# A change to a kernel

A Trainium2 kernel in Tile. Each change is traced through the code before it is run; then its result is given, and at the end why.

## The inputs

The reference program's inputs, by name, type and shape:

~~~text
x: float32 [32, 128, 512]
cond_1024: float32 [32, 512]
L0_cond_ln_g: float32 [512]
L0_cond_ln_b: float32 [512]
L0_cond_Wg: float32 [512, 512]
L0_cond_bg: float32 [512]
L0_cond_Wb: float32 [512, 512]
L0_cond_bb: float32 [512]
L0_cond_Wqkv: float32 [1536, 512]
L0_cond_bqkv: float32 [1536]
L0_cond_Wp: float32 [512, 512]
L0_cond_bp: float32 [512]
L0_cond_W1: float32 [2048, 512]
L0_cond_b1: float32 [2048]
L0_cond_W2: float32 [512, 2048]
L0_cond_b2: float32 [512]
L1_cond_norm1_w: float32 [512]
L1_cond_film1_w: float32 [512, 1024]
L1_cond_film1_b: float32 [1024]
L1_cond_q_w: float32 [512, 512]
L1_cond_q_b: float32 [512]
L1_cond_k_w: float32 [512, 512]
L1_cond_k_b: float32 [512]
L1_cond_v_w: float32 [512, 512]
L1_cond_v_b: float32 [512]
L1_cond_proj_w: float32 [512, 512]
L1_cond_proj_b: float32 [512]
L1_cond_norm2_w: float32 [512]
L1_cond_film2_w: float32 [512, 1024]
L1_cond_film2_b: float32 [1024]
L1_cond_mlp_w1: float32 [512, 2048]
L1_cond_mlp_b1: float32 [2048]
L1_cond_mlp_w2: float32 [2048, 512]
L1_cond_mlp_b2: float32 [512]
~~~

## The kernel

This version passes the check below. Parts that the changes do not touch are left out, as marked.

~~~python
from contextlib import ExitStack
import concourse.bass as bass
import concourse.tile as tile
from concourse import mybir
from concourse.bass import ts
from concourse.masks import make_identity
from concourse._compat import with_exitstack
FP = mybir.dt.float32
FR = mybir.dt.float32r
U16 = mybir.dt.uint16
AF = mybir.ActivationFunctionType
ALU = mybir.AluOpType
AX = mybir.AxisListType
B, N, D = 32, 128, 512
P = 128
KC = D // P
HEADS, HD = 16, 32
F = 4 * D
FC = F // P
G = 4
NG = B // G
EPS_LN = 1e-5
EPS_RMS = 1e-6
ISD = float(D) ** -0.5
C_BQ0, C_BK0, C_BV0, C_BK1, C_BV1, C_B1 = range(0, 24, 4)
NCOLS = C_B1 + FC
(R_BG, R_LNG, R_LNB, R_BB, R_SC1, R_SH1, R_N1, R_SC2, R_SH2, R_N2,
 R_BP0, R_BP1, R_B2, R_BQ1) = range(14)
PARTS = ((0, 0), (0, 1), (1, 0))
@with_exitstack
def cond_seq_kernel(ctx: ExitStack, tc, x, condT, wcond, w0, w1, wk1, wm1, wm2, cols, rows, out):
    nc = tc.nc
    ctx.enter_context(nc.allow_non_contiguous_dma(reason="broadcast rows"))
    const = ctx.enter_context(tc.tile_pool(name="const", bufs=1))
    big = ctx.enter_context(tc.tile_pool(name="big", bufs=19))
    dp = ctx.enter_context(tc.tile_pool(name="dp", bufs=6))
    pp = ctx.enter_context(tc.tile_pool(name="pp", bufs=8))
    lp = ctx.enter_context(tc.tile_pool(name="lp", bufs=7))
    sm = ctx.enter_context(tc.tile_pool(name="sm", bufs=4))
    dram = ctx.enter_context(tc.tile_pool(name="dram", bufs=1, space=bass.MemoryType.DRAM))
    ps_mm = ctx.enter_context(tc.tile_pool(name="ps_mm", bufs=2, space=bass.MemoryType.PSUM))
    ps_s = ctx.enter_context(tc.tile_pool(name="ps_s", bufs=2, space=bass.MemoryType.PSUM))
    ps_e = ctx.enter_context(tc.tile_pool(name="ps_e", bufs=4, space=bass.MemoryType.PSUM))
    def mm_tile(name):
        return ps_mm.tile([P, D], FP, tag="mm", name=name)
    def s_tile(name):
        return ps_s.tile([P, D], FP, tag="s", name=name)
    def e_bank(name):
        return ps_e.tile([P, D], FP, tag="e", name=name)
    def w_tile(name, dt=FR, shape=(P, KC, D)):
        return big.tile(list(shape), dt, tag="w", name=name)
    def d_tile(name, dt=FR, shape=(P, 2, D)):
        return dp.tile(list(shape), dt, tag="d", name=name)
    def p_tile(name, dt=FP, shape=(P, D)):
        return pp.tile(list(shape), dt, tag="p", name=name)
    def l_tile(name, dt=FP, shape=(P, D)):
        return lp.tile(list(shape), dt, tag="l", name=name)
    def r_tile(name):
        return const.tile([P, D], FP, tag="row", bufs=3, name=name)
    def chunks(t, n=KC):
        return t.rearrange("p (c f) -> p c f", c=n)
    def load(t, src, by=None):
        (by or nc.sync).dma_start(out=t, in_=src)
        return t
    def row_of(r, n=P, make=p_tile):
        t = make(f"row{r}")
        load(t[:n], rows[r].partition_broadcast(n))
        return t
    ident = const.tile([P, P], FP, name="ident")
    make_identity(nc, ident)
    nc.scalar.preload_act_table_set("natural_log_exp_and_others")
    neghalf = const.tile([P, 1], FP, name="neghalf")
    nc.gpsimd.memset(neghalf, -0.5)
    ones = const.tile([P, P], FP, name="ones")
    nc.gpsimd.memset(ones, 1.0)
    col = load(const.tile([P, NCOLS], FP, name="col"), cols)
    cT = load(const.tile([P, KC, B], FP, name="cT"), condT)
    pick = const.tile([P, G], FP, name="pick")
    over = const.tile([P, P], FR, name="over")
    nc.vector.tensor_copy(over, ones)
    rootd = const.tile([P, HD], FP, name="rootd")
    nc.vector.memset(rootd, float(D) ** 0.5)
    nmx = const.tile([P, 4, 32], FP, name="nmx")
    nc.gpsimd.memset(nmx, 0.0)
    def split_sb(pair, sl, src, eng=None):
        hi, lo = (t[sl] for t in pair)
        nc.vector.tensor_copy(hi, src)
        (eng or nc.gpsimd).tensor_tensor(lo, src, hi.bitcast(FP), ALU.subtract)
    def split_ps(pair, sl, ps):
        hi, lo = (t[sl] for t in pair)
        nc.scalar.copy(hi, ps)
        nc.vector.tensor_tensor(lo, ps, hi.bitcast(FP), ALU.subtract)
    def w_pair(name):
        return w_tile(f"{name}h"), w_tile(f"{name}l")
    def d_pair(name):
        t = d_tile(name)
        return t[:, 0], t[:, 1]
    def load_split(name, src):
        pair = w_pair(name)
        for k in range(KC):
            st = load(p_tile(f"{name}s{k}"), src[:, k])
            split_sb(pair, (slice(None), k), st, nc.vector if k % 2 else nc.gpsimd)
        return pair
    def split_w(pair, raw, k, eng, copy=None):
        hi, lo = (t[:, k] for t in pair)
        (copy or nc.scalar.copy)(hi, raw[:, k])
        eng.tensor_tensor(lo, raw[:, k], hi.bitcast(FP), ALU.subtract)
    def sub(pair, *sl):
        return tuple(t[(slice(None), *sl)] for t in pair)
    def mm3(make, terms, done=None):
        calls = [(a[pa], b[pb]) for a, b in terms for pa, pb in PARTS]
        n = len(calls)
        st = {}
        def call(j):
            if j == 0:
                st["ps"] = make()
            nc.tensor.matmul(st["ps"], *calls[j], start=(j == 0), stop=(j == n - 1))
            if j == n - 1 and done:
                done(st["ps"])
        return [lambda j=j: call(j) for j in range(n)]
    def blocks(stream, n):
        def block(j):
            for call in stream[j : j + n]:
                call()
        return [lambda j=j: block(j) for j in range(0, len(stream), n)]
    def run(*streams):
        order = sorted(
            ((j + 0.5) / len(s), i, j) for i, s in enumerate(streams) for j in range(len(s))
        )
        for _, i, j in order:
            streams[i][j]()
    mod = dram.tile([B, 2, D], FP, name="mod")
    NM = KC * 2 * B
    mod0 = const.tile([P, NM], FP, name="mod0")
    later = {}
    def by_features(dst, tiles):
        ps = s_tile("pscT")
        n = 2 * B // len(tiles)
        for c in range(KC):
            for j, a in enumerate(tiles):
                o = 2 * B * c + n * j
                nc.tensor.transpose(ps[:, o : o + n], a[:n, ts(c, P)], ident[:n, :n])
        nc.scalar.copy(dst, ps[:, :NM])
    def cond_l0(wc, rows4, sel4):
        ps, psg = mm_tile("psc"), mm_tile("pscg")
# ... lines 146 to 153 left out
        for k in range(KC):
            for j, q in enumerate((0, 96)):
                nc.tensor.matmul(
                    ps[q : q + B], cT[:, k, :], wc[k // 2][:, 2 * j + k % 2],
                    start=False, stop=(k == KC - 1),
                )
        nc.scalar.copy(b, ps[96 : 96 + B])
        nc.vector.tensor_tensor(a, ps[:B], lng, ALU.mult)
        nc.vector.tensor_tensor(lnb, ps[:B], lnb, ALU.mult)
        nc.vector.tensor_tensor(b, b, lnb, ALU.add)
        for j, t in enumerate((a, b)):
            nc.sync.dma_start(out=mod[:, j], in_=t)
        yield
    def cond_w(j):
        return load(w_tile(f"wc{j}", FP), wcond[:, j])
    def cond_layer(i, r_sc, r_sh, r_n):
        ws = [cond_w(2 + 2 * i + j) for j in range(2)]
        a = p_tile(f"ca{i}")
        for j, r in enumerate((r_sc, r_sh)):
            load(a[32 * j : 32 * j + 32], rows[r].partition_broadcast(32))
        n = row_of(r_n, B)[:B]
        def work():
            ps = mm_tile(f"psc{i}")
            for k in range(KC):
                for j in range(2):
                    nc.tensor.matmul(
                        ps[32 * j : 32 * j + 32], cT[:, k, :], ws[j][:, k],
                        start=(k == 0), stop=(k == KC - 1),
                    )
            nc.vector.tensor_tensor(a[: 2 * B], ps[: 2 * B], a[: 2 * B], ALU.add)
            nc.vector.scalar_tensor_tensor(a[:B], a[:B], 1.0, n, ALU.add, ALU.mult)
            if i == 0:
                w, sums = l_tile("scw"), sm.tile([P, 1], FP, tag="v", name="shw")
                nc.vector.tensor_tensor(w[:B], a[:B], wu[:B], ALU.mult)
                nc.vector.scalar_tensor_tensor(
                    w[B : 2 * B], a[B : 2 * B], 1.0, wu[B : 2 * B], ALU.mult, ALU.mult,
                    accum_out=sums[B : 2 * B],
                )
                nc.sync.dma_start(out=scw, in_=w[:B])
                nc.sync.dma_start(out=shw, in_=sums[B : 2 * B])
                load(later["shw"], shw.rearrange("b o -> (b o)").partition_broadcast(P))
            later[i] = a
        return work
    scw = dram.tile([B, D], FP, name="scw")
    shw = dram.tile([B, 1], FP, name="shw")
    later["shw"] = const.tile([P, B], FP, name="shwt")
    def mod_rows(b):
        t = d_tile(f"mod_{b}", FP)
        load(
            t.rearrange("p a d -> p (a d)"),
            mod[b].rearrange("a d -> (a d)").partition_broadcast(P),
        )
        return t[:, 0], t[:, 1]
    xs = [[x[ts(b, P), :] for b in range(B)]]
    for n in range(2):
        xs.append([dram.tile([P, D], FP, name=f"xs{n}_{b}") for b in range(B)])
    def load_x(layer, b, tag="x"):
        return load(l_tile(f"{tag}{layer}_{b}"), xs[layer][b])
    def stats_of(name, t, kind):
        st = sm.tile([P, 6], FP, tag="st", name=f"st{name}")
        nc.vector.bn_stats(st, t)
        mv = sm.tile([P, 2], FP, tag="mv", name=f"mv{name}")
        nc.vector.bn_aggr(mv, st)
        v = sm.tile([P, 1], FP, tag="v", name=f"v{name}")
# ... lines 218 to 224 left out
        r = sm.tile([P, 1], FP, tag="r", name=f"r{name}")
        nc.gpsimd.tensor_tensor(r, v, neghalf, ALU.pow)
        return mv[:, 0:1], r
    hs = {}
    def group_tiles(layer, b):
        g, i = divmod(b, G)
        name = f"n{layer}_{b}"
        if i == 0:
            hs[layer, g] = w_pair(name), w_tile(f"{name}f", FP) if layer else None
        return hs[layer, g]
    class Prep:
        def __init__(self, b):
            self.b, self.name = b, f"n0_{b}"
            self.X = load_x(0, b)
        def stats(self):
            self.m, self.r = stats_of(self.name, self.X, "ln")
        def norm(self):
            X = self.X
            nc.vector.tensor_scalar(X, X, self.m, self.r, ALU.subtract, ALU.mult)
        def turn(self):
            b = self.b
            ps = s_tile(f"pst{self.name}")
            for c in range(KC):
                nc.tensor.transpose(ps[:, ts(c, P)], self.X[:, ts(c, P)], ident)
            dst = self.dst = p_tile(f"h{self.name}", FP, (P, KC, P))
            for c in range(KC):
                q = 2 * B * c + b
# ... lines 252 to 260 left out
        def parts(self):
            pair, _ = group_tiles(0, self.b)
            hi, lo = (t[:, :, ts(self.b % G, P)] for t in pair)
            nc.scalar.copy(hi, self.dst)
            nc.vector.tensor_tensor(lo, self.dst, hi.bitcast(FP), ALU.subtract)
        def rest(self):
            self.turn()
            self.parts()
    class Turned:
        def __init__(self, layer, b):
            self.layer, self.b, self.name = layer, b, f"n{layer}_{b}"
            self.X = load_x(layer, b)
            if layer == 1:
                if b % G == 0:
                    us1[b // G] = sm.tile([P, G], FP, tag="us", name=f"us{self.name}")
        def stats(self):
            self.m, self.r = stats_of(self.name, self.X, "rms" if self.layer else "ln")
        def norm(self):
            X, m, r = self.X, self.m, self.r
            if self.layer:
                nc.vector.tensor_scalar(X, X, r, None, ALU.mult)
            else:
                nc.vector.tensor_scalar(X, X, m, r, ALU.subtract, ALU.mult)
            if self.layer == 1:
                g, i = divmod(self.b, G)
                nc.vector.tensor_tensor(
                    us1[g][:, i : i + 1], us0[:, self.b : self.b + 1], r, ALU.mult
                )
        def halves(self):
            X = self.X
            t = d_tile(f"t{self.name}", FP)
            self.a, self.t = t[:, 0], t[:, 1]
            halves = self.a.bitcast(U16)
            nc.scalar.copy(
                halves.rearrange("p (e d) -> p e d", e=2),
                X.bitcast(U16).rearrange("p (d e) -> p e d", e=2),
            )
            nc.sync.dma_start_transpose(
                out=self.t.bitcast(U16).rearrange("p (k f) -> p k f", f=P), in_=halves
            )
        def merge(self):
            nc.vector.tensor_copy(
                self.a.bitcast(U16).rearrange("p (f e) -> p e f", e=2),
                self.t.bitcast(U16).rearrange("p (e f) -> p e f", e=2),
            )
        def rest(self):
            layer, b = self.layer, self.b
            dst, m, o = chunks(self.t), mod0, 0
            sl = (slice(None), slice(None), ts(b % G, P))
            if layer < 2:
                self.pair, full = group_tiles(layer, b)
            if layer:
                m, o = later["mods"], NM * (layer - 1)
            if layer == 1:
                dst = full[sl]
            for c in range(KC):
                q = o + 2 * B * c + b
                nc.scalar.activation(
                    dst[:, c], self.a[:, ts(c, P)], AF.Identity,
                    bias=m[:, q + B : q + B + 1], scale=m[:, q : q + 1],
                )
            if layer == 2:
                nc.sync.dma_start(out=hTd[b], in_=dst)
                return
            self.hi, self.lo = (t[sl] for t in self.pair)
            self.dst = dst
            nc.scalar.copy(self.hi, dst)
        def low(self, eng=None):
            if self.layer < 2:
                (eng or (nc.gpsimd if self.layer else nc.vector)).tensor_tensor(
                    self.lo, self.dst, self.hi.bitcast(FP), ALU.subtract
                )
    class Pipeline:
        LOAD, START, LAST = -2, ((6, "merge"), (1, "norm"), (0, "stats")), ((6, "rest"), (1, "halves"), (7, "low"))
        def __init__(self, begins):
            self.begins, self.made = begins, {}
        def at(self, slot, steps):
            for behind, step in steps:
                t = slot - behind
                if t in self.made:
                    getattr(self.made[t], step)()
        def start(self, slot):
            if slot - self.LOAD in self.begins:
                self.made[slot - self.LOAD] = self.begins[slot - self.LOAD]()
            self.at(slot, self.START)
        def end(self, slot):
            self.at(slot, self.LAST)
    us1 = {}
    us0 = const.tile([P, B], FP, name="us0")
    xr = {b: dram.tile([P, D], FP, name=f"xr{b}") for b in range(B - G, B)}
# ... lines 351 to 355 left out
    def weighted(name, w, o):
        acc = p_tile(name)
        nc.vector.tensor_scalar(acc, w[0], col[:, o : o + 1], None, ALU.mult)
        for k in range(1, KC):
            nc.vector.scalar_tensor_tensor(
                acc, w[k], col[:, o + k : o + k + 1], acc, ALU.mult, ALU.add
            )
        return acc
    def over_rows(name, acc):
        ps = mm_tile(name)
        nc.tensor.matmul(ps, ones, acc, start=True, stop=True)
        return ps
    def l0_row(got):
        acc, bp = got
        nc.vector.scalar_tensor_tensor(
            row0, over_rows("psrow0", acc), ISD, bp, ALU.mult, ALU.add
        )
    def values0(b):
        g, i = divmod(b, G)
        hT = hs[0, g][0]
        def done(ps):
            if i == 0:
                vs[g] = w_tile(f"v{g}", FP)
            nc.scalar.copy(vs[g][:, i], ps)
        return mm3(
            lambda: mm_tile(f"psv{b}"),
            [(sub(hT, k, ts(i, P)), sub(W0["v"], k)) for k in range(KC)],
            done,
        )
    def qk0(s):
        g, c = divmod(s, KC)
        hT = hs[0, g][0]
        qk[s] = d_tile(f"qk{s}", FP)
        streams = []
        for a, (nm, bias) in enumerate((("q", C_BQ0), ("k", C_BK0))):
            def done(ps, a=a, bias=bias):
                nc.scalar.activation(
                    qk[s][:, a], ps, AF.Identity, bias=col[:, bias + c : bias + c + 1], scale=1.0
                )
            streams.append(mm3(
                lambda nm=nm: mm_tile(f"ps{nm}{s}"),
                [(sub(W0[nm], k, ts(c, P)), sub(hT, k)) for k in range(KC)],
                done,
            ))
        return streams
    def energies(s):
        banks = [e_bank(f"pse{s}_{r}") for r in range(4)]
        q, k = qk[s][:, 0], qk[s][:, 1]
        def call(i, r):
            nc.tensor.matmul(
                banks[r][:, ts(i, P)],
                q[32 * r : 32 * r + 32, ts(i, P)],
                k[32 * r : 32 * r + 32, ts(i, P)],
                start=True, stop=True,
            )
        run([lambda i=i, r=r: call(i, r) for i in range(G) for r in range(4)])
        t = nmx
        nm = sm.tile([P, 4, G], FP, tag="nm", name=f"nm{s}")
        for r in range(4):
            nc.vector.tensor_reduce(nm[:, r], chunks(banks[r]), AX.X, ALU.max, negate=True)
        nc.vector.tensor_copy(t[:, :, :G].bitcast(FR), nm)
        nc.vector.tensor_tensor(t[:, :, G : 2 * G], nm, t[:, :, :G], ALU.subtract)
    def maxima(s):
        ps = e_bank(f"psm{s}")[:, :P]
        nc.tensor.transpose(ps, nmx.rearrange("p r j -> p (r j)"), ident)
        mT[s] = ps
    def spread_maxima(s):
        t = sm.tile([P, G, P], FR, tag="mT", name=f"mT{s}", bufs=1)
        nc.vector.tensor_tensor(
            t, mT[s][:, None, :].to_broadcast([P, G, P]),
            pick[:, :, None].to_broadcast([P, G, P]), ALU.mult,
        )
        mT[s] = t.rearrange("p i q -> p (i q)")
    def exponentials(s):
        banks = [e_bank(f"pst{s}_{r}") for r in range(4)]
        q, k = qk[s][:, 0], qk[s][:, 1]
        for r in range(4):
            rr = slice(32 * r, 32 * r + 32)
            nc.tensor.matmul(banks[r], over[rr], mT[s][rr], start=True, stop=False)
        for i in range(G):
            for r in range(4):
                rr = slice(32 * r, 32 * r + 32)
                nc.tensor.matmul(
                    banks[r][:, ts(i, P)], k[rr, ts(i, P)], q[rr, ts(i, P)],
                    start=False, stop=(i == G - 1),
                )
        es[s] = []
        for r in range(4):
            e = p_tile(f"e{s}_{r}")
            nc.scalar.activation(e, banks[r], AF.Exp)
            es[s].append(e)
    def heads_out(s):
        g, c = divmod(s, KC)
        e, v = es.pop(s), vs[g]
        if c == 0:
            os_[g] = w_pair(f"o{g}")
        pso, pss = s_tile(f"pso{s}"), s_tile(f"pss{s}")
        for i in range(G):
            for r in range(4):
                rr = slice(32 * r, 32 * r + 32)
                nc.tensor.matmul(
                    pso[rr, ts(i, P)], v[:, i, 32 * (4 * c + r) : 32 * (4 * c + r) + 32],
                    e[r][:, ts(i, P)], start=True, stop=True,
                )
        for r in range(4):
            nc.tensor.matmul(
                pss[32 * r : 32 * r + 32], rootd, e[r], start=True, stop=True
            )
        w = p_tile(f"rs{s}")
        nc.scalar.activation(w, pss, AF.Ln)
        nc.scalar.activation(w, w, AF.Exp, scale=-1.0)
        nc.vector.tensor_tensor(pss, pss, w, ALU.mult)
        nc.vector.tensor_tensor(w, pso, w, ALU.mult)
        nc.vector.scalar_tensor_tensor(w, pss, 2.0, w, ALU.subtract, ALU.mult, reverse0=True)
        hi, lo = (t[:, c] for t in os_[g])
        nc.scalar.copy(hi, w)
        nc.gpsimd.tensor_tensor(lo, w, hi.bitcast(FP), ALU.subtract)
    class End:
        def __init__(self, b, late=False):
            self.b = b
            self.X = load_x(0, b, "xe")
            if not late:
                self.more()
        def more(self):
            b = self.b
            self.sc, self.sh = mod_rows(b)
        def bias(self):
            nc.gpsimd.tensor_tensor(self.X, self.X, row0, ALU.add)
        def stream(self):
            g, i = divmod(self.b, G)
            def done(ps):
                self.ps = ps
            return mm3(
                lambda: mm_tile(f"psp{self.b}"),
                [(sub(os_[g], k, ts(i, P)), sub(W0["p"], k)) for k in range(KC)],
                done,
            )
        def add(self):
            nc.vector.tensor_tensor(self.X, self.ps, self.X, ALU.add)
        def put_off(self):
            self.held = dram.tile([P, D], FP, name=f"held{self.b}")
            nc.sync.dma_start(out=self.held, in_=self.X)
        def take_up(self):
            self.X = load(l_tile(f"xl{self.b}"), self.held)
            self.more()
        def first(self, eng=None):
            X = self.X
            m, self.r = stats_of(f"e{self.b}", X, "ln")
            self.t = p_tile(f"te{self.b}")
            nc.vector.scalar_tensor_tensor(self.t, X, m, self.sc, ALU.subtract, ALU.mult)
            (eng or nc.gpsimd).tensor_tensor(X, X, self.sh, ALU.add)
        def second(self):
            X = self.X
            nc.vector.scalar_tensor_tensor(X, self.t, self.r, X, ALU.mult, ALU.add)
            nc.sync.dma_start(out=xs[1][self.b], in_=X)
        def sums(self):
            b = self.b
            self.w = load(p_tile(f"scw{b}"), scw[b].partition_broadcast(P))
        def third(self):
            X, b = self.X, self.b
            nc.vector.scalar_tensor_tensor(
                self.w, X, 1.0, self.w, ALU.mult, ALU.mult, accum_out=us0[:, b : b + 1]
            )
            if b in xr:
                nc.gpsimd.tensor_tensor(self.w, X, row1, ALU.add)
                nc.sync.dma_start(out=xr[b], in_=self.w)
    cq = const.tile([P, KC], FP, name="cq")
    W1 = {}
    def l1_wu(acc):
        nc.scalar.copy(wu, over_rows("pswu", acc))
    w1d = [dram.tile([P, KC, D], FP, name=f"w1dm{q}") for q in "hl"]
    def l1_m(a, bb):
        banks = [e_bank(f"psm{c}") for c in range(KC)]
        st = {}
        def call(k, c):
            nc.tensor.matmul(
                banks[c], a[k][:, ts(c, P)], bb[k], start=(k == 0), stop=(k == KC - 1)
            )
        def done(c):
            pair = d_pair(f"w1m{c}")
            split_ps(pair, (slice(None),), banks[c])
            for t, q in zip(pair, w1d):
                nc.sync.dma_start(out=q[:, c], in_=t.bitcast(FP))
        return [lambda k=k, c=c: call(k, c) for k in range(KC) for c in range(KC)], done
    def l1_load():
        W1["m"] = w_pair("w1m")
        for t, q in zip(W1["m"], w1d):
            load(t.bitcast(FP), q)
    def l1_vp(a, bb, c):
        if c == 0:
            W1["vp"] = w_pair("w1vp")
        ps = mm_tile(f"psvp{c}")
        for k in range(KC):
            nc.tensor.matmul(ps, a[:, k], bb[k], start=(k == 0), stop=(k == KC - 1))
        split_ps(W1["vp"], (slice(None), c), ps)
    def l1_cq(c):
        w, bq = load(p_tile(f"wk{c}"), wk1[:, c]), row_of(R_BQ1)
        def work():
            nc.vector.scalar_tensor_tensor(
                w, w, 1.0, bq, ALU.mult, ALU.mult, accum_out=cq[:, c : c + 1]
            )
        return work
    def l1_row(got):
        acc, bp = got
        nc.vector.tensor_tensor(row1, over_rows("psrow1", acc), bp, ALU.add)
    Ts, V1, S1 = {}, {}, {}
    def keys1(g):
        hT = hs[1, g][0]
        Ts[g] = w_tile(f"T{g}", FP)
        calls = []
        for c in range(KC):
            def done(ps, c=c):
                nc.scalar.activation(
                    Ts[g][:, c], ps, AF.Identity, bias=cq[:, c : c + 1], scale=1.0
                )
            calls.append(mm3(
                lambda c=c: (e_bank if g or c else mm_tile)(f"psT{g}_{c}"),
                [(sub(W1["m"], k, ts(c, P)), sub(hT, k)) for k in range(KC)],
                done,
            ))
        return calls
    def values1(g):
        hT = hs[1, g][0]
        calls = []
        for i in range(G):
            def done(ps, i=i):
                if i % 2 == 0:
                    V1[g, "t"] = w_tile(f"V{g}_{i}", FR, (P, 2, 2, D))
                t = V1[g, "t"]
                V1[g, i] = t[:, i % 2, 0], t[:, i % 2, 1]
                split_ps(V1[g, i], (slice(None),), ps)
            calls.append(mm3(
                lambda i=i: mm_tile(f"psV{g}_{i}"),
                [(sub(hT, k, ts(i, P)), sub(W1["vp"], k)) for k in range(KC)],
                done,
            ))
        return calls
    def scores1(g):
        full = hs[1, g][1]
        ps = e_bank(f"pss{g}")
        S1[g] = ps
        def call(i, c):
            nc.tensor.matmul(
                ps[:, ts(i, P)], Ts[g][:, c, ts(i, P)], full[:, c, ts(i, P)],
                start=(c == 0), stop=(c == KC - 1),
            )
        return [lambda i=i, c=c: call(i, c) for i in range(G) for c in range(KC)]
    def softmax1(g):
        ps, us = S1[g], us1[g]
        nc.gpsimd.tensor_tensor(us, us, later["shw"][:, ts(g, G)], ALU.add)
        nm = sm.tile([P, G], FP, tag="nm", name=f"nm1_{g}")
        nc.vector.tensor_reduce(nm, chunks(ps), AX.X, ALU.max)
        nc.vector.tensor_tensor(nm, nm, us, ALU.add)
        nc.vector.tensor_tensor(nm, us, nm, ALU.subtract)
        nc.vector.tensor_scalar(nm, nm, ISD, None, ALU.mult)
        total = sm.tile([P, G], FP, tag="total", name=f"total1_{g}")
        e = p_tile(f"e1_{g}")
        for i in range(G):
            nc.scalar.activation(
# ... lines 615 to 618 left out
    def divided1(g):
        e, total = S1[g]
        inv = sm.tile([P, G], FP, tag="inv", name=f"inv1_{g}")
        nc.vector.reciprocal(inv, total)
        nc.vector.tensor_tensor(
            chunks(e), chunks(e), inv[:, :, None].to_broadcast([P, G, P]), ALU.mult
        )
        S1[g] = e
    def turn1(g):
        e = S1[g]
        pst = s_tile(f"psaT{g}")
        for i in range(G):
            nc.tensor.transpose(pst[:, ts(i, P)], e[:, ts(i, P)], ident)
        aT = d_pair(f"aT{g}")
        split_ps(aT, (slice(None),), pst)
        S1[g] = aT
    class Out:
        def __init__(self, b):
            self.b = b
            self.X = load(l_tile(f"xe1_{b}"), xr.get(b, xs[1][b]))
        def bias(self):
            if self.b not in xr:
                nc.gpsimd.tensor_tensor(self.X, self.X, row1, ALU.add)
        def stream(self):
            X = self.X
            g, i = divmod(self.b, G)
            def done(ps):
                nc.vector.tensor_tensor(X, ps, X, ALU.add)
                nc.sync.dma_start(out=xs[2][self.b], in_=X)
            return mm3(
                lambda: e_bank(f"pso1_{self.b}"), [(sub(S1[g], ts(i, P)), V1[g, i])], done
            )
    NA, FH, NP = 7, FC // 2, NG // 2
    C_A11, C_A12, C_S2, C_S3, C_A22, C_S1, C_S4 = range(NA)
    ad = dram.tile([FH, 2, P, NA * 2 * P], FP, name="ad")
    hTd = [dram.tile([P, KC, P], FP, name=f"hTd{b}") for b in range(B)]
    w2d = [dram.tile([P, KC, D], FP, name=f"w2d{q}") for q in range(4)]
    wb, At, Bt, ud = {}, {}, {}, {}
    class Weights:
        SLOTS = ((C_A11, 0), (C_A12, 1), (C_A22, 3), (C_S1, 3), (C_S3, 2), (C_S2, 0), (C_S4, 1))
        SUMS = {
            1: ((3, 2, 3, ALU.add),),
            2: ((2, 0, 2, ALU.subtract), (0, 3, 0, ALU.subtract)),
            3: ((1, 1, 0, ALU.subtract),),
        }
        TURNS = ((0, 1), (2,), (3,), (4, 5), (6,))
        def __init__(self, n):
            self.n = n
            self.q, self.k = divmod(n, 2)
            self.t = w_tile(f"wm{n}", FP)
            for j in range(2):
                load(self.t[:, 2 * j : 2 * j + 2], wm1[:, self.q + 2 * j, self.k :: 2])
        def heads(self, j):
            self.his = []
            for u in self.TURNS[j]:
                c, slot = self.SLOTS[u]
                hi = l_tile(f"wmh{self.n}{c}", FR)
                nc.scalar.copy(hi, self.t[:, slot])
                self.put(c, 0, hi)
                self.his.append((c, slot, hi))
        def tails(self, j):
            for c, slot, hi in self.his:
                lo = l_tile(f"wml{self.n}{c}", FR)
                nc.gpsimd.tensor_tensor(lo, self.t[:, slot], hi.bitcast(FP), ALU.subtract)
                self.put(c, 1, lo)
            for o, a, b, op in self.SUMS.get(j, ()):
                nc.gpsimd.tensor_tensor(self.t[:, o], self.t[:, a], self.t[:, b], op)
        def put(self, c, part, t):
            dst = ad[4 * self.q : 4 * self.q + 4, part, :, (2 * c + self.k) * P : (2 * c + self.k + 1) * P]
            nc.sync.dma_start(
                out=dst.rearrange("f p j -> p f j"), in_=chunks(t.bitcast(FP))
            )
    def a_load(n, h, by=None):
        t = w_tile(f"A{n}{'hl'[h]}").rearrange("p c f -> p (c f)")[:, : NA * 2 * P]
        load(t.bitcast(FP), ad[n % FH, h], by)
        At.setdefault(n, []).append(t.rearrange("p (c k f) -> p c k f", c=NA, k=2))
    class Columns:
        def __init__(self, n, i):
            self.n, self.i = n, i
            self.r = [
                load(p_tile(f"hT{n}_{i}{j}", FP, (P, KC, P)), hTd[2 * G * n + G * j + i])
                for j in range(2)
            ]
        def sums(self):
            n, i = self.n, self.i
            if i == 0:
                Bt[n] = [w_pair(f"B{n}{nm}") for nm in "xuv"]
                t = w_tile(f"B{n}y")
                Bt[n].append((t[:, :2], t[:, 2:]))
            r1, r2 = self.r
            t = d_tile(f"T{n}_{i}", FP, (P, 2 * KC, P))
            nc.vector.tensor_tensor(t[:, 0:2], r2[:, :2], r1[:, :2], ALU.subtract)
            nc.vector.tensor_tensor(t[:, 2:4], r2[:, 2:], r2[:, :2], ALU.subtract)
            nc.vector.tensor_tensor(t[:, 4:6], r2[:, 2:], t[:, 0:2], ALU.subtract)
            nc.vector.tensor_tensor(t[:, 6:8], t[:, 4:6], r1[:, 2:], ALU.subtract)
            self.parts = [
                (*(p[:, :, ts(i, P)] for p in pair), src, eng)
                for pair, src, eng in zip(
                    Bt[n],
                    (r1, t[:, :4], t[:, 4:], r2[:, 2:]),
                    (nc.vector,) * 4,
                )
            ]
        def heads(self):
            for hi, lo, src, eng in self.parts:
                nc.scalar.copy(hi, src)
        def tails(self):
            for hi, lo, src, eng in self.parts:
                eng.tensor_tensor(lo, src, hi.bitcast(FP), ALU.subtract)
    def hidden(n, fp):
        x, u, v, y = Bt[n]
        A = At.pop(n * FH + fp)
        cols_of = {C_A11: (x, 0), C_A12: (x, 2), C_S2: (v, 0), C_S3: (u, 2), C_A22: (v, 2), C_S1: (u, 0), C_S4: (y, 0)}
        t, late = {}, []
        def gelu(nm, half, f):
            nc.scalar.activation(
                t[nm], t[nm], AF.Gelu, bias=col[:, C_B1 + f : C_B1 + f + 1], scale=1.0
            )
            if half:
                ud[n, f] = dram.tile([P, D], FP, name=f"ud{n}_{f}")
                nc.sync.dma_start(out=ud[n, f], in_=t[nm])
                return
            us[f] = whole_u(n, 0, f, t[nm], late)
        def done(c, ps):
            if c == C_A11:
                t["a"] = p_tile(f"ca{n}_{fp}")
                nc.scalar.copy(t["a"], ps)
            elif c == C_A12:
                t["11"] = p_tile(f"c11{n}_{fp}")
                nc.vector.tensor_tensor(t["11"], ps, t["a"], ALU.add)
                gelu("11", 0, fp)
            elif c == C_S2:
                nc.vector.tensor_tensor(t["a"], ps, t["a"], ALU.add)
            elif c == C_S3:
                t["b"] = p_tile(f"cb{n}_{fp}")
                nc.vector.tensor_tensor(t["b"], ps, t["a"], ALU.add)
                late.pop()()
            elif c == C_A22:
                t["21"] = p_tile(f"c21{n}_{fp}")
                nc.vector.tensor_tensor(t["21"], t["b"], ps, ALU.subtract)
                gelu("21", 0, fp + FH)
            elif c == C_S1:
# ... lines 761 to 763 left out
            else:
                nc.vector.tensor_tensor(t["a"], ps, t["a"], ALU.add)
                late.pop()()
                gelu("a", 1, fp)
        us = {}
        products = [
            mm3(
                lambda c=c: (s_tile if c % 2 else mm_tile)(f"psh{n}_{fp}{c}"),
                [
                    (tuple(a[:, c, k] for a in A), sub(cols_of[c][0], cols_of[c][1] + k))
                    for k in range(2)
                ],
                lambda ps, c=c: done(c, ps),
            )
            for c in range(NA)
        ]
        return products, us
    def whole_u(n, half, f, t, late):
        pair = d_pair(f"u{n}{half}_{f}s")
        nc.scalar.copy(pair[0], t)
        late.append(
            lambda: nc.vector.tensor_tensor(pair[1], t, pair[0].bitcast(FP), ALU.subtract)
        )
        return pair
    def weighted_u(accs, f, u, first, last):
        def call(i, j):
            pa, pb = PARTS[j]
            nc.tensor.matmul(
                accs[i], u[pa][:, ts(i, P)], wb[f // 4][pb][:, f % 4, :],
                start=(first and j == 0), stop=(last and j == len(PARTS) - 1),
            )
        return [lambda i=i, j=j: call(i, j) for i in range(G) for j in range(len(PARTS))]
    class Sums:
        def __init__(self, h):
            self.h = h
            self.X = [load_x(2, h * G + i, "xe") for i in range(G)]
        def bias(self):
            for X in self.X:
                nc.gpsimd.tensor_tensor(X, X, row2, ALU.add)
        def end(self, accs):
            for i, X in enumerate(self.X):
                nc.vector.tensor_tensor(X, accs[i], X, ALU.add)
                nc.sync.dma_start(out=out[ts(self.h * G + i, P), :], in_=X)
    def banks(h):
        return [e_bank(f"acc{h}_{i}") for i in range(G)]
    def wb_load(q):
        wb[q] = w_pair(f"w2b{q}")
        load(wb[q][1].bitcast(FP), w2d[q])
    def wb_piece(f):
        hi, lo = (t[:, f % 4] for t in wb[f // 4])
        nc.vector.tensor_copy(hi, lo.bitcast(FP))
        nc.gpsimd.tensor_tensor(lo, lo.bitcast(FP), hi.bitcast(FP), ALU.subtract)
    def layer2(n, started=None):
        state = {}
        last = n + 1 == NP
        us, accs, late = {}, None, []
        def hook(fp, j):
            if not last:
                if j == 0:
                    state[fp] = Turned(2, 2 * G * (n + 1) + fp)
# ... lines 824 to 840 left out
        for fp in range(FH):
# ... lines 842 to 845 left out
            else:
                products, u = hidden(n, fp)
                w2 = []
                if fp:
                    accs = accs or banks(2 * n)
                    for f in (fp - 1, fp - 1 + FH):
                        w2 += weighted_u(accs, f, us.pop(f), f == 0, False)
                for j in range(NA):
                    run(products[j])
                    run(w2[j * len(w2) // NA : (j + 1) * len(w2) // NA])
                    hook(fp, j)
                us.update(u)
# ... lines 858 to 860 left out
        def take(f):
            if f < FC:
                raw_u[f] = load(p_tile(f"ur{n}_{f}"), ud[n, f])
        def split(f):
            if f < FC:
                us2[f] = whole_u(n, 1, f, raw_u.pop(f), late)
                late.pop()()
        raw_u, us2 = {}, {}
        for f in range(3):
# ... lines 870 to 872 left out
        for f in (FH - 1, FC - 1):
            run(weighted_u(accs, f, us.pop(f), False, f == FC - 1))
        state["sums"].end(accs)
        if not last:
            state[FH - 1].merge()
            state[FH - 1].rest()
        accs = banks(2 * n + 1)
        columns = {}
        for f in range(FC):
# ... lines 882 to 884 left out
            i, q = divmod(f - 1, 3)
            if not last and 0 <= i < G and q == 0:
                columns[i] = Columns(n + 1, i)
            if not last and 0 <= i < G and q == 2:
                columns[i].sums()
                columns[i].heads()
            if not last and 0 < i <= G and q == 0:
                columns[i - 1].tails()
            if f == 11:
                state["sums"] = Sums(2 * n + 1)
            if f == 14:
                state["sums"].bias()
            run(weighted_u(accs, f, us2.pop(f), f == 0, f == FC - 1))
        state["sums"].end(accs)
    STEPS = KC * NG
    ENGINES = mybir.EngineType
    ordered = {ENGINES.PE, ENGINES.DVE, ENGINES.Activation, ENGINES.Pool}
    def by_chunk(tiles, j):
        return [tiles[k // 2][:, 2 * j + k % 2] for k in range(KC)]
    def load_two(name, src):
        tiles = [w_tile(f"{name}{h}", FP) for h in range(2)]
        for k in range(KC):
            dst = tiles[k // 2].rearrange("p (j k) d -> p j k d", j=2)[:, :, k % 2]
            load(dst, src[:, :2, k])
        return tiles
    raw, L1 = {}, {}
    with tc.manual_schedule(engines=ordered):
        rows4 = p_tile("rows4")[:4]
        load(rows4, rows[R_BG : R_BB + 1])
        w1r = load_two("w1r", w1)
        l1a, l1b = (by_chunk(w1r, j) for j in range(2))
        preps = [Prep(i) for i in range(2)]
        wc = load_two("wc", wcond)
        preps += [Prep(i) for i in range(2, G)]
        for j, nm in enumerate("qkv"):
            raw[nm] = w_tile(f"w0r{nm}", FP)
            for k in (0, 2):
                load(raw[nm][:, k : k + 2], w0[:, j, k : k + 2])
        sel4 = p_tile("sel4")[:4, :P]
        nc.vector.tensor_copy(
            sel4.rearrange("p (r j) -> p r j", r=4), ident[:4, :4, None].to_broadcast([4, 4, 32])
# ... lines 926 to 939 left out
            for p in half:
                p.stats()
            if half[0] is preps[0]:
                for p in half:
                    p.norm()
        next(cond)
        run(product[8:11])
        W0.update({nm: w_pair(f"w0{nm}") for nm in "qkv"})
        for p in preps[2:]:
            p.norm()
        for k in range(KC):
            split_w(W0["q"], raw["q"], k, nc.vector if k // 2 else nc.gpsimd)
        by_features(mod0, later["rows0"])
        for i, p in enumerate(preps):
            p.turn()
            if i:
                preps[i - 1].parts()
            if i + 1 < G:
                run(product[11 + i : 12 + i])
        preps[-1].parts()
        run(product[14:])
        for k in range(KC):
            split_w(W0["k"], raw["k"], k, nc.gpsimd if k % 2 else nc.vector)
        first = [Prep(G), Prep(G + 1)]
        raw["p"] = load(w_tile("w0rp", FP), w0[:, 3])
        for k in range(KC):
            product_end(k)
        q, k0 = qk0(0)
        run(q)
        for k in range(2):
            split_w(W0["v"], raw["v"], k, nc.vector if k % 2 else nc.gpsimd)
        run(k0)
        for k in range(2, KC):
            split_w(W0["v"], raw["v"], k, nc.vector if k % 2 else nc.gpsimd, nc.vector.tensor_copy)
        for p in first:
            p.stats()
            p.norm()
        run(values0(0))
        run(values0(1))
        first[0].rest()
        for i in range(2, G):
            run(values0(i))
        W0["p"] = w_pair("w0p")
    ready = first[1]
    def l1_chunk(j, c):
        return load(d_tile(f"w1c{j}_{c}", FP, (P, KC, P)), w1[:, j, :, ts(c, P)])
    def row_stage():
        t = load(w_tile("w1r3", FP), w1[:, 3])
        L1[3] = [t[:, k] for k in range(KC)]
    def stage(work, get):
        def begin():
            got = get()
            return lambda: work(got)
        return begin
    extras = {
        0: stage(l1_wu, lambda: weighted("wwu", l1a, C_BK1)),
        1: stage(
            l0_row,
            lambda: (weighted("wrow0", [raw["p"][:, k] for k in range(KC)], C_BV0), row_of(R_BP0)),
        ),
        2: lambda: cond_layer(0, R_SC1, R_SH1, R_N1),
        3: lambda: cond_layer(1, R_SC2, R_SH2, R_N2),
        26: row_stage,
        27: stage(l1_row, lambda: (weighted("wrow1", L1[3], C_BV1), row_of(R_BP1))),
    }
    for c in range(KC):
        extras[STEPS - KC + c] = stage(
            lambda a, c=c: l1_vp(a, L1[3], c), lambda c=c: l1_chunk(2, c)
        )
    FIRST1 = STEPS - G - 1
    def coming(s):
        if s + G + 2 < B:
            return Turned(0, s + G + 2)
        return Turned(1, s - FIRST1) if s >= FIRST1 else None
    CQ = range(7, 15, 2)
    W_FIRST, W_STEPS = 4, len(Weights.TURNS)
    with tc.manual_schedule(engines=ordered):
        new, end, past = coming(0), None, None
        staged = None
        for s in range(STEPS):
            q, k = qk0(s + 1) if s + 1 < STEPS else ([], [])
            energies(s)
            if s == 0:
                ready.rest()
                ready = None
            if ready:
                ready.merge()
            if 0 < s <= B - G:
                run(values0(s - 1 + G))
            if s >= STEPS - KC:
                staged()
                staged = None
            run(q[: 8 if s == 0 else len(q)])
            if s == 0:
                maxima(s)
                run(q[8:])
            projection = end.stream() if end else []
            ahead = 5 if s == STEPS - 1 else 7
            run(projection[:ahead])
            if s:
                maxima(s)
            if s in (0, STEPS - 1):
                spread_maxima(s)
            if ready:
                ready.rest()
            if new:
                new.stats()
            if 0 < s < STEPS - 1:
                spread_maxima(s)
            if ready and s == STEPS - 1:
                ready.low(nc.vector)
            if new:
                new.norm()
            if end:
                end.bias()
            if ready and s < STEPS - 1:
                ready.low()
            if end:
                run(projection[ahead:])
                end.add()
                end.first()
            elif staged:
                staged()
                staged = None
            wn, wj = divmod(s - W_FIRST, W_STEPS)
            if s in (3, 4):
                by_features(later["mods"][:, ts(s - 3, NM)], [later[s - 3]])
            if new:
                new.halves()
            exponentials(s)
            q2, late = divmod(s - W_FIRST, 3)
            if not late and 0 <= q2 < 4:
                nc.scalar.dma_start(out=w2d[q2], in_=wm2[:, q2])
            if 0 <= wn < KC:
                weights.heads(wj)
                weights.tails(wj)
            if past:
                past.third()
                past = None
            if "cq" in L1:
                L1.pop("cq")()
            if end:
                end.second()
                past = end
            if s == 0:
                staged = extras[0]()
            if s < KC:
                split_w(W0["p"], raw["p"], s, nc.gpsimd)
            coming_stage = extras[s + 1]() if s + 1 in extras else None
            run(k)
            if s == STEPS - 1:
                K = keys1(0)
                run(K[0])
            heads_out(s)
            ready, new = new, coming(s + 1) if s + 1 < STEPS else None
            end = End(s + 1 - G, s + 1 == STEPS) if s + 1 >= G else None
            if past:
                past.sums()
            if s in CQ:
                L1["cq"] = l1_cq(CQ.index(s))
            if staged:
                staged()
            staged = coming_stage
            if s == 2:
                later["mods"] = r_tile("mods")
            wn, wj = divmod(s + 1 - W_FIRST, W_STEPS)
            if 0 <= wn < KC and wj == 0:
                weights = Weights(wn)
            if s == STEPS - 2:
                l1_load()
        ends = [end]
        begins = {2 * b - 22: lambda b=b: Turned(1, b) for b in range(2 * G, B)}
        for b, slot in ((G + 1, -11), (G + 2, -10), (G + 3, -8)):
            begins[slot] = lambda b=b: Turned(1, b)
        pipe = Pipeline(begins)
        for slot in (-11, -10):
            pipe.made[slot] = begins[slot]()
        V = values1(0)
        products = [K[1], K[2], 0, K[3], 1, V[0], 2, V[1], 3, V[2], V[3]]
        for u, stream in enumerate(products):
            pipe.start(u - 11)
            if u == 1:
                ready.merge()
            if isinstance(stream, int):
                e = ends[stream]
                e.bias()
                run(e.stream())
                e.add()
                e.put_off()
                if stream + 1 < G:
                    ends.append(End((NG - 1) * G + stream + 1, True))
            else:
                run(stream)
            if u == 1:
                ready.rest()
                past.third()
            if u == 2:
                ready.low()
            pipe.end(u - 11)
        at = [(1, 5), (2, 5), (3, 5), (4, 1), (4, 5), (5, 1), (5, 3), (5, 5)]
        batches = [0, 1, 4, 5, 2, 6, 3, 7]
        columns, FIRST = {}, 2 * G * (NG - 2)
        columns_at = {FIRST + 2 * i: i for i in range(G)}
        tokens = Pipeline(
            {2 * G * g + u: lambda b=b: Turned(2, b) for (g, u), b in zip(at, batches)}
        )
        for g in range(NG - 1):
            K, V = keys1(g + 1), values1(g + 1)
# ... lines 1148 to 1204 left out
        for f in (0, FH):
            wb_piece(f)
        for i, o in enumerate(outs):
            run(o.stream())
            if i == 0:
                run(products[6])
        row2 = load(r_tile("row2"), rows[R_B2].partition_broadcast(P))
        for q in (1, 3):
            wb_load(q)
        for n in range(NP):
            layer2(n, started if n == 0 else None)
def kernel(**inputs):
# ... lines 1217 to 1220 left out
    def by_parts(*ws):
        w = np.concatenate(ws, axis=1)
        k, m = w.shape
        return w.reshape(k // P, P, m // D, D).transpose(1, 2, 0, 3)
    def chunked(v):
        return v.reshape(-1, P).T
# ... lines 1227 to 1246 left out
    feeds = {
# ... lines 1248 to 1252 left out
        "w0": by_parts(wqkv[:, 0].T, wqkv[:, 1].T, wqkv[:, 2].T, a["L0_cond_Wp"].T),
        "w1": by_parts(
            a["L1_cond_q_w"].T, a["L1_cond_k_w"].T, a["L1_cond_v_w"].T, a["L1_cond_proj_w"]
        ),
# ... lines 1257 to 1264 left out
    for name, v in feeds.items():
        v = np.ascontiguousarray(v)
        arrays[f"in_{name}"] = v
        args.append(
            nc.dram_tensor(
# ... lines 1270 to 1272 left out
    args.append(nc.dram_tensor("out_dram", (B * N, D), FP, kind="ExternalOutput").ap())
# ... lines 1274 to 1278 left out
~~~

## The check

Each version is built for the chip and then run in the instruction-level simulator with its race detector on. The run must end, and the outputs must be finite and agree with the reference within bounds. A version can fail by a data race, a semaphore race, a deadlock, NaN or inf, wrong values, a read of memory that it has not written, or a refusal by the build. The simulator fills memory that was never written with NaN and refuses most reads of bytes that still belong to an earlier tile. Tile gives a tile its slot at its first write; tiles of one tag take their slots in the order in which the code first writes them, while other ready work may be reordered; a deadlock over slots is found when the kernel is built.

## Change 1, to the kernel above

~~~diff
--- before.py
+++ after.py
@@ -545,8 +545,9 @@
         if c == 0:
             W1["vp"] = w_pair("w1vp")
         ps = mm_tile(f"psvp{c}")
-        for k in range(KC):
-            nc.tensor.matmul(ps, a[:, k], bb[k], start=(k == 0), stop=(k == KC - 1))
+        calls = [(a[pa][:, k], bb[pb][:, k]) for k in range(KC) for pa, pb in PARTS]
+        for j, (x, y) in enumerate(calls):
+            nc.tensor.matmul(ps, x, y, start=(j == 0), stop=(j == len(calls) - 1))
         split_ps(W1["vp"], (slice(None), c), ps)
     def l1_cq(c):
         w, bq = load(p_tile(f"wk{c}"), wk1[:, c]), row_of(R_BQ1)
@@ -982,7 +983,7 @@
         W0["p"] = w_pair("w0p")
     ready = first[1]
     def l1_chunk(j, c):
-        return load(d_tile(f"w1c{j}_{c}", FP, (P, KC, P)), w1[:, j, :, ts(c, P)])
+        return load(p_tile(f"w1c{j}_{c}", FP, (P, KC, P)), w1[:, j, :, ts(c, P)])
     def row_stage():
         t = load(w_tile("w1r3", FP), w1[:, 3])
         L1[3] = [t[:, k] for k in range(KC)]
@@ -999,13 +1000,11 @@
         ),
         2: lambda: cond_layer(0, R_SC1, R_SH1, R_N1),
         3: lambda: cond_layer(1, R_SC2, R_SH2, R_N2),
-        26: row_stage,
+        24: row_stage,
         27: stage(l1_row, lambda: (weighted("wrow1", L1[3], C_BV1), row_of(R_BP1))),
     }
     for c in range(KC):
-        extras[STEPS - KC + c] = stage(
-            lambda a, c=c: l1_vp(a, L1[3], c), lambda c=c: l1_chunk(2, c)
-        )
+        extras[STEPS - KC + c] = lambda c=c: lambda: l1_vp(L1.pop(("chunk", c)), L1["p"], c)
     FIRST1 = STEPS - G - 1
     def coming(s):
         if s + G + 2 < B:
@@ -1076,6 +1075,22 @@
             if past:
                 past.third()
                 past = None
+            if s in (STEPS - KC - 3, STEPS - KC - 2):
+                if "p" not in L1:
+                    L1["p"] = w_pair("w1p")
+                o = 2 * (s - STEPS + KC + 3)
+                for j in (o, o + 1):
+                    hi, lo = (t[:, j] for t in L1["p"])
+                    nc.scalar.copy(hi, L1[3][j])
+                    nc.gpsimd.tensor_tensor(lo, L1[3][j], hi.bitcast(FP), ALU.subtract)
+            c = s + 1 - (STEPS - KC)
+            if 0 <= c < KC:
+                raw_c = L1.pop(("raw", c))
+                pair = d_tile(f"w1cp{c}", FR, (P, 2, D))
+                pair = tuple(pair[:, j].rearrange("p (k d) -> p k d", k=KC) for j in range(2))
+                nc.scalar.copy(pair[0], raw_c)
+                nc.gpsimd.tensor_tensor(pair[1], raw_c, pair[0].bitcast(FP), ALU.subtract)
+                L1["chunk", c] = pair
             if "cq" in L1:
                 L1.pop("cq")()
             if end:
@@ -1095,6 +1110,9 @@
             end = End(s + 1 - G, s + 1 == STEPS) if s + 1 >= G else None
             if past:
                 past.sums()
+            c = s + 2 - (STEPS - KC)
+            if 0 <= c < KC:
+                L1["raw", c] = l1_chunk(2, c)
             if s in CQ:
                 L1["cq"] = l1_cq(CQ.index(s))
             if staged:
~~~

### Trace

1. The diff, hunk by hunk.
 - `l1_vp`: four single matmuls become 12 over `PARTS`, with `a` and `bb` now hi/lo pairs. It touches one `mm` bank.
 - `l1_chunk`: the raw chunk moves from tag `d` to tag `p`, shape (P, KC, P).
 - `extras`: `row_stage` moves from key 26 to 24. Keys 28 to 31 become lambdas that pop `("chunk", c)` and read `L1["p"]`.
 - Main loop: at s = 25 and 26 a new `w_pair("w1p")` (tag `w`, two tiles) is filled by ScalarE and GpSimd. At s = 27..30 a `d` tile receives the split chunk.
 - End of the loop body: `L1["raw", c]` is loaded at s = 26..29.

2. Names and trips. `STEPS` = 4 * 8 = 32. The raw chunk with `c = s + 2 - 28` is 0 at s = 26 and 3 at s = 29. The split with `c = s + 1 - 28` is 0 at s = 27 and 3 at s = 30, so each `L1.pop(("raw", c))` follows its load by one step. `extras[28]()` is called at s = 27 and returns the inner lambda. At s = 28 the line `if s >= STEPS - KC: staged()` runs it, after the chunk was stored at s = 27. The last trip, c = 3, is split at s = 30 and consumed at s = 31. Every key exists when it is popped.

3. `row_stage` returns None, as it did at key 26. It is now called at s = 23, so `L1[3]` exists at s = 25 (pieces 0 and 1), at s = 26 (pieces 2 and 3), and for `weighted("wrow1", ...)` at s = 26. Data order holds.

4. Operands of the new matmuls. `x` is `a[pa][:, k]`, 128 by 128 in float32r; `y` is `bb[pb][:, k]`, 128 by 512 in float32r. The output is [P, D] fp32, which is 2 KiB or one bank, the limit the Trainium skill's PSUM page gives for one matmul. Only j = 0 has `start`, so a single accumulation group is open there. GpSimd reads and writes SBUF only in the new subtracts. Nothing illegal shows.

5. Small tags. A `p` tile of (P, KC, P) fp32 is 2 KiB per partition, the same as (P, D). A `d` tile of (P, 2, D) is the 4 KiB that tag already has, so no pool's bytes grow. The serious question is the slot count of tag `w`: `big` has `bufs=19`, and the change adds two tiles. Is there room?

6. Lifetimes around s = 25, from the printed lines.
 - `W0` pairs q, k, v, p: 8 tiles. q and k are read until `qk0(31)` at s = 30, v until `values0(31)` at s = 28, p by `End.stream` to the end.
 - `hs[0, 6]`: 2 tiles. `qk0(s + 1)` reads group 6 for indices 24..27, so its last read is at s = 26, in `run(k)`.
 - `hs[0, 7]`: 2 tiles. `Turned(0, b)` runs `rest` at s = b - 5, so b = 28 first writes it at s = 23. It is read until s = 30.
 - `vs[6]`: 1 tile, read by `heads_out` until s = 27.
 - `vs[7]`: 1 tile, first written by `values0(28)`, which is `values0(s - 1 + G)` at s = 25, before the new block.
 - `os_[5]`: 2 tiles. `End(b)` is active at s = b + 4, so group 5 is read at s = 24..27.
 - `os_[6]`: 2 tiles, taken by `heads_out(24)` and read until s = 31.
 - `w1r3`: 1 tile, now loaded from s = 23 and read until s = 26.
 The sum is 8 + 2 + 2 + 1 + 1 + 2 + 2 + 1 = 19, so all slots are taken before the first write of `w1p`.

7. Does the count agree with the passing code? There `row_stage` is called at s = 25, making 18 + 1 = 19, exactly `bufs`. At s = 28 the passing code holds q, k, p (6, with v released by `values0(31)` ahead of `staged()`), `hs[0, 7]` 2, `vs[7]` 1, `os_[6]` and `os_[7]` 4, `w1r3` 1, `vp` 2 and `hs[1, 0]` 3, again 19. The method fits the constant. The early `w1r3` also finds room: at s = 23 the last `Weights` tile and `os_[4]` have their final reads before or at that step.

8. So `nc.scalar.copy(hi, L1[3][j])` at s = 25 needs a 20th slot, and the lo tile a 21st. What could release one? The earliest candidate is `hs[0, 6]`, after the `qk0(27)` matmuls at s = 26. `w1r3` needs later pieces of this same block, and `os_[5]` and `vs[6]` last until s = 27.

9. Can PE reach s = 26's `run(k)` while ScalarE waits? `tc.manual_schedule(engines=ordered)` keeps PE, DVE, Activation and Pool in code order. Behind the waiting copy on ScalarE stand the evacuations of `run(k)` at s = 25 (`nc.scalar.activation(qk[s][:, a], ps, AF.Identity, ...)`) and of `values0(29)` (`nc.scalar.copy(vs[g][:, i], ps)`). `ps_mm` has `bufs=2`. PE fills one bank with k of 26 and another with `values0(29)`. The q stream of 27 then needs an `mm` bank that only those blocked ScalarE copies release. PE stops before the last read of `hs[0, 6]`. ScalarE waits for the slot, the slot waits for PE, and PE waits for ScalarE.

10. Could omitted lines alter this? Lines 351 to 355, 926 to 939 and others are unseen, but they can at most add `w` tiles; none can end the printed reads above earlier. Later, at s = 28, `w1p` would hold two slots where the old code held one, making 20, a second shortage at the same place as the constant's margin.

11. Weighing. Names, shapes, accumulation flags and chunk timing close. The slot cycle in tag `w` follows on every schedule that keeps the four engines in order, and it is met when the build allocates slots, before any data runs. The forecast is a deadlock found at the build, at the first write of `w1p` in step s = 25.

Verdict before the run: it deadlocks (chance of passing: 4 in 100).

### Result

The version deadlocked.

~~~text
DeadlockException: Deadlock detected!
Tile xe0_25_6376 (needed by I-6377, InstDMACopy from kernel.py::63) is waiting for a slot of tag 'l' of pool 'lp' (bufs=7); all of that tag's slots are held by x1_0_5957, x1_1_6150, x1_2_6374, xe0_21_5571, xe0_22_5768, xe0_23_5960, xe0_24_6152.
Tile w1ph_5716 (needed by I-5718, InstTensorCopy from kernel.py::1084) is waiting for a slot of tag 'w' of pool 'big' (bufs=19); all of that tag's slots are held by n0_24h_4435, n0_24l_4436, n0_28h_5248, n0_28l_5249, o5h_4735, o5l_4736, o6h_5537, o6l_5538, v6_4817, v7_5619, w0kh_337, w0kl_338, w0ph_576, w0pl_577, w0qh_335, w0ql_336, w0vh_339, w0vl_340, w1r3_5329.
If the tiles on a line above must be live at the same time, raise bufs= for their tag or give some of them another tag.
  line 1292, in kernel: with tile.TileContext(nc, schedule_with_timeline_sim=True) as tc:
~~~

## Trying a fix

Steps 6 to 9 found it: at s = 25 w1ph, the hi tile of `w1p`, asks tag w of pool big for a slot beyond bufs=19, and the nineteen holders listed, w1r3 among them, match the step's sum. The xe0_25 line on tag l (bufs=7) likely only follows.

~~~diff
--- before.py
+++ after.py
@@ -546,7 +546,12 @@
             W1["vp"] = w_pair("w1vp")
         ps = mm_tile(f"psvp{c}")
-        calls = [(a[pa][:, k], bb[pb][:, k]) for k in range(KC) for pa, pb in PARTS]
-        for j, (x, y) in enumerate(calls):
-            nc.tensor.matmul(ps, x, y, start=(j == 0), stop=(j == len(calls) - 1))
+        for k in range(KC):
+            pair = d_pair(f"w1p{c}_{k}")
+            split_sb(pair, (slice(None),), bb[k])
+            for j, (pa, pb) in enumerate(PARTS):
+                nc.tensor.matmul(
+                    ps, a[pa][:, k], pair[pb],
+                    start=(k == 0 and j == 0), stop=(k == KC - 1 and j == len(PARTS) - 1),
+                )
         split_ps(W1["vp"], (slice(None), c), ps)
     def l1_cq(c):
@@ -1005,5 +1010,5 @@
     }
     for c in range(KC):
-        extras[STEPS - KC + c] = lambda c=c: lambda: l1_vp(L1.pop(("chunk", c)), L1["p"], c)
+        extras[STEPS - KC + c] = lambda c=c: lambda: l1_vp(L1.pop(("chunk", c)), L1[3], c)
     FIRST1 = STEPS - G - 1
     def coming(s):
@@ -1076,12 +1081,4 @@
                 past.third()
                 past = None
-            if s in (STEPS - KC - 3, STEPS - KC - 2):
-                if "p" not in L1:
-                    L1["p"] = w_pair("w1p")
-                o = 2 * (s - STEPS + KC + 3)
-                for j in (o, o + 1):
-                    hi, lo = (t[:, j] for t in L1["p"])
-                    nc.scalar.copy(hi, L1[3][j])
-                    nc.gpsimd.tensor_tensor(lo, L1[3][j], hi.bitcast(FP), ALU.subtract)
             c = s + 1 - (STEPS - KC)
             if 0 <= c < KC:
~~~

All twelve products stay, but `w1r3` is split piece by piece into short-lived `d` tiles, so tag w returns to 19. In `l1_vp` tag d holds one qk, mod rows, one turned tile, the chunk pair and a piece: 5 of 6. Tag p is tighter: at s = 27 the raw chunk makes nine claims on 8, yet `past.third()` on VectorE frees one without waiting for the blocked exponential. That count is the main risk. Chance of passing: 77 in 100.

The patched version passed the check.

The run confirms that tags `w`, `d` and `p` have enough slots on this schedule, though not the counts themselves; it was not on a chip. The patch cures the fault for the check and keeps the three-part products. It gives up splitting the weight once, ahead of use: `split_sb` now runs before each group of matmuls, for every chunk. `24: row_stage` now takes its slot earlier than needed; key 26 would serve, untested.

## Why change 1 failed

The rule comes from the check's text and the code: a tile takes its slot at its first write, and a new claim on a full tag has to be met by a release that does not wait for that claim. Here the earliest release is the end of `qk0(27)` on PE. `energies(26)` comes before it and reads the k half of `qk[26]`, whose evacuation stands behind the new copy on ScalarE. Before the change `L1[3]` stayed whole in one tile, so tag `w` peaked at exactly its 19 slots.

On a chip. The build stops while the instructions are being ordered, so no program exists and nothing reaches a chip.

The trace in hindsight. Steps 6 to 8 decided it, and they hold.

Step 9 is false in its path: "another with `values0(29)`. The q stream of 27 then needs an `mm` bank". PE stops earlier, at `energies(26)`, which precedes `values0(29)` at s = 26. The cycle stands.

Step 10's guess that unseen lines cannot free a slot in time is borne out by the printed holder list. Its second shortage at s = 28 was never reached; the patched version has no `w1p` pair in tag `w`, so it lacks that shortage. Step 5 left the slot counts of `p` and `d` open; the patched version passed with more tiles in both than the kernel before the change asks for at some steps.

To carry over. When a change adds tiles to a shared tag, such as the hi and lo tiles of a split weight, count that tag's live tiles at the first write, and find the earliest release in the ordered engines' code order. If the tag is full and that release comes only after work waiting behind the new write, the build deadlocks.
